# A change to a kernel

A Trainium2 kernel in raw Bass. Each change is traced through the code before it is run; then its result is given, and at the end why.

## The inputs

From the reference program:

~~~python
kernel_name = 'mk_sandwich_d2_jaxref_r4_3179f4'
~~~

The reference program's inputs, by name, type and shape:

~~~text
L0_attn_x: float32 [2, 1024, 1024]
L0_attn_Win: float32 [128, 1024]
L0_attn_bin: float32 [128]
L0_attn_ln1_w: float32 [4, 128]
L0_attn_ln1_b: float32 [4, 128]
L0_attn_phz_re: float32 [4, 128]
L0_attn_phz_im: float32 [4, 128]
L0_attn_lc_re: float32 [4, 128]
L0_attn_lc_im: float32 [4, 128]
L0_attn_sc_lin: float32 [4, 128]
L0_attn_ln2_w: float32 [4, 128]
L0_attn_ln2_b: float32 [4, 128]
L0_attn_W1: float32 [4, 512, 128]
L0_attn_b1: float32 [4, 512]
L0_attn_W2: float32 [4, 128, 512]
L0_attn_b2: float32 [4, 128]
L0_attn_lnl_w: float32 [128]
L0_attn_lnl_b: float32 [128]
L0_attn_Wout: float32 [1024, 128]
L0_attn_bout: float32 [1024]
L0_ffn_w1q: float32 [2752, 256]
L0_ffn_a1: float32 [2, 1024]
L0_ffn_b1: float32 [2752, 2]
L0_ffn_w3q: float32 [2752, 256]
L0_ffn_a3: float32 [2, 1024]
L0_ffn_b3: float32 [2752, 2]
L0_ffn_w2q: float32 [1024, 688]
L0_ffn_a2: float32 [2, 2752]
L0_ffn_b2: float32 [1024, 2]
L1_attn_Wq: float32 [1024, 1024]
L1_attn_Wkv: float32 [1024, 512]
L1_attn_Wo: float32 [1024, 1024]
L1_attn_bo: float32 [1024]
L1_ffn_W_org: float32 [1024, 1024]
L1_ffn_lora_down: float32 [8, 1024, 64]
L1_ffn_lora_up: float32 [8, 64, 1024]
L1_ffn_lora_keys: float32 [8, 128]
L1_ffn_Wq: float32 [128, 1024]
~~~

## The kernel

This version passes the check below. Parts that the changes do not touch are left out, as marked.

~~~python
from contextlib import ExitStack
import numpy as np
import concourse.bass as bass
from concourse import mybir
F32 = mybir.dt.float32
F32R = mybir.dt.float32r
ACT = mybir.ActivationFunctionType
ALU = mybir.AluOpType
AX = mybir.AxisListType.X
MUL, ADD, SUB = ALU.mult, ALU.add, ALU.subtract
NT = 16
D = 1024
EPS = 1e-5
FH = 2752
# ... lines 15 to 21 left out
class Sig:
    def __init__(self, k, name, by=1, of=None, n=0):
        self.s = of.s if of else k.ctx.enter_context(k.nc.semaphore("s_" + name))
        self.by, self.n = by, n + (of.n if of else 0)
    def __call__(self, n):
        return self.s, (self.n + n) * self.by
class Own:
# ... lines 29 to 37 left out
    def wait(self, n=None):
        self.e.wait_ge(self.s, self.n if n is None else n)
class K:
    def __init__(self, nc, ctx, io, out):
        self.nc, self.ctx, self.io, self.out = nc, ctx, io, out
# ... lines 43 to 68 left out
    def bank(self, b, n=1):
        return self.PS[:, 512 * b:512 * (b + n)]
# ... lines 71 to 75 left out
class Tail:
# ... lines 77 to 119 left out
    def stats(self, e, own, src, s, var):
        own(e.bn_stats(s[:, 0:6], src[:, 0:512]))
        own(e.bn_stats(s[:, 6:12], src[:, 512:1024]))
        own.wait()
        own(e.bn_aggr(s[:, 12:14], s[:, 0:12]))
        own.wait()
# ... lines 126 to 154 left out
    def act_y(self, e, t, y):
# ... lines 156 to 162 left out
        e.activation(self.ys[t % len(self.ys)], y, ACT.Identity, scale=s[:, 15:16], bias=s[:, 16:17]).then_inc(k.y_yn.s, 1)
# ... lines 164 to 168 left out
def load_bias(e, own, bias, ones, buf, loaded, sig):
# ... lines 170 to 172 left out
    own.wait()
    own(e.tensor_copy(bias[0:1, :], buf[0:1, :]))
    own(e.tensor_copy(bias[32:33, :], buf[32:33, :]))
    own.wait()
    e.tensor_tensor(bias[32:33, :], buf[32:33, :], bias[32:33, :].bitcast(F32), SUB).then_inc(sig.s, 1)
class StageA:
    def __init__(self, k, x_src, x_dst, xn_dst):
        self.k, self.x_src = k, x_src
        nc = k.nc
        with ExitStack() as ctx:
            def sb(name, shape, dt=F32):
                return ctx.enter_context(nc.sbuf_tensor("a_" + name, shape, dt))
# ... lines 185 to 238 left out
    def plan(self):
# ... lines 240 to 272 left out
        before = "phase", 1
# ... lines 274 to 281 left out
        for q in range(4):
            h = "h0", 2 * q + 1
            for l in range(4):
# ... lines 285 to 288 left out
                other = ("scans", q - 1, l) if q % 2 else ("scans", q + 1, l - 1) if l else None
# ... lines 290 to 372 left out
        for key, (_, _, after) in steps.items():
# ... lines 374 to 404 left out
    def sp(self, e):
        k, io, T = self.k, self.k.io, self.tail
        e.dma_start(self.xin[0][:, :], self.x_src[0:128, :]).then_inc(self.ldx[0].s, 16)
        e.dma_start(k.cst[:, :], io["cst"][:, 0:392]).then_inc(k.cst_in.s, 16)
        e.dma_start(k.maskw[:, 384:512], io["cst"][:, 392:520]).then_inc(k.cst_in.s, 16)
        e.dma_start(self.vec[:, :], io["vecs"]).then_inc(self.ldw["vec"].s, 16)
        e.dma_start(self.xin[1][:, :], self.x_src[128:256, :]).then_inc(self.ldx[1].s, 16)
        e.dma_start(self.win_in, io["winT"].rearrange("(c p) n -> p c n", p=128)).then_inc(self.ldw["win"].s, 16)
        for t in range(2, NT):
            if t >= 4:
                e.wait_ge(*self.tr(t - 3))
            e.dma_start(self.xin[t % 4][:, :], self.x_src[128 * t:128 * t + 128, :]).then_inc(self.ldx[t % 4].s, 16)
            if t == 7:
                e.dma_start(self.w1[:, :, :], io["w1T"].rearrange("l p n -> p l n")).then_inc(self.ldw["rest"].s, 16)
                for l in range(4):
                    e.dma_start(self.w2[:, l, :, :], io["w2T"][l].rearrange("(c p) n -> p c n", p=128)).then_inc(self.ldw["rest"].s, 16)
                e.dma_start(self.wout[:, :], io["woutT"]).then_inc(self.ldw["rest"].s, 16)
                e.dma_start(self.bo_in, io["bout"].partition_broadcast(64)).then_inc(self.ldw["bout"].s, 16)
        for t in range(4):
            e.wait_ge(*self.tr(13 + t))
# ... lines 425 to 468 left out
    def pe_tr(self, e, t):
# ... lines 470 to 479 left out
        m.then_inc(self.tr.s, 1)
# ... lines 481 to 494 left out
        k, T, q, c, before = self.k, self.tail, t // 4, 128 * (t % 4), self.out_before(t)
# ... lines 496 to 520 left out
    def pe_step(self, e, name, q, i):
# ... lines 522 to 535 left out
        elif name == "turn":
            e.wait_ge(*self.scale(nth["scale", q, i]))
# ... lines 538 to 541 left out
        elif name == "up":
# ... lines 543 to 548 left out
            e.matmul(k.bank(B0 + m % 2), self.w1[:, l, 128 * m:128 * m + 128], W["y"][:, :], start=True,
                     stop=True).then_inc(self.up.s, 1)
# ... lines 551 to 556 left out
    def act(self, e):
        k, T = self.k, self.tail
        own = k.mine["act"].on(e)
        for name, *at in self.order["act"]:
            if name[:2] == "b_":
                self.then.first_act(e, name, *at)
            elif name == "winh":
                e.wait_ge(*self.ldw["win"](1))
                e.copy(self.win_h[:, :, :], self.win_in).then_inc(self.winh.s, 1)
            elif name == "tanh":
                e.wait_ge(*self.rinv(2))
                e.activation(self.sm[:, 5, :], self.sm[:, 4, :], ACT.Tanh).then_inc(self.rho.s, 1)
# ... lines 569 to 582 left out
    def act_xn(self, e, t):
        s, x = self.k.small[:, t % 8, :], self.xin[t % 4]
        e.wait_ge(*self.nm(t + 1))
        e.activation(x[:, :], x[:, :], ACT.Identity, scale=s[:, 15:16], bias=s[:, 16:17]).then_inc(self.xn.s, 1)
    def act_xh(self, e, t):
        e.wait_ge(*self.tr(t + 1))
        if t >= 4 and t % 2 == 0:
            e.wait_ge(*self.wmm(t // 2 - 1))
        cols = slice(128 * (t % 2), 128 * (t % 2) + 128)
# ... lines 592 to 610 left out
    def act_step(self, e, own, name, q, i):
# ... lines 612 to 619 left out
        elif name == "affine":
# ... lines 621 to 625 left out
            e.activation(W["y"][:, :], k.bank(B0 + 1), f, scale=w, bias=b).then_inc(self.affine.s, 1)
        elif name == "hid":
            m = i % 4
            e.wait_ge(*self.up(nth["up", q, i]))
            e.activation(self.hid[q][:, m, :], k.bank(B0 + m % 2), ACT.Silu, bias=self.V("b1", i)).then_inc(self.silu.s, 1)
    def dve(self, e):
        k, T = self.k, self.tail
        own = k.mine["dve"].on(e)
# ... lines 634 to 636 left out
        for name, *at in self.order["dve"]:
# ... lines 638 to 646 left out
            elif name == "winl":
                e.wait_ge(*self.winh(1))
                e.tensor_tensor(self.win_l[:, :, :], self.win_in, self.win_h[:, :, :].bitcast(F32), SUB).then_inc(self.winl.s, 1)
# ... lines 650 to 673 left out
    def dve_xl(self, e, t):
        e.wait_ge(*self.xh(t + 1))
        cols = slice(128 * (t % 2), 128 * (t % 2) + 128)
        xh, xl = self.xT[t // 2 % 2]
        e.tensor_tensor(xl[:, :, cols], self.k.bank(self.tr_bank(t), 2).rearrange("p (c n) -> p c n", c=8),
                        xh[:, :, cols].bitcast(F32), SUB).then_inc(self.xl.s, 1)
    def phasors(self, e, own, part):
        r2, t0, z0, rinv, r, rho, c0, s0, i1, i2, t1, t2 = (self.sm[:, n, :] for n in range(12))
        if part == 0:
# ... lines 683 to 685 left out
            own.wait()
            own(e.tensor_tensor(r2, r2, t0, ADD))
            own.wait()
# ... lines 689 to 694 left out
        own.wait()
        own(e.tensor_tensor(c0, t1, z0, ADD))
        own(e.tensor_tensor(s0, self.V4("pim"), rinv, MUL))
        own.wait()
        own(e.tensor_tensor(t1, c0, self.V4("lre"), MUL))
        own(e.tensor_tensor(t2, s0, self.V4("lim"), MUL))
        own.wait()
        own(e.tensor_tensor(i1, t1, t2, SUB))
        own.wait()
        own(e.tensor_tensor(t1, s0, self.V4("lre"), MUL))
        own(e.tensor_tensor(t2, c0, self.V4("lim"), MUL))
        own.wait()
        own(e.tensor_tensor(t1, t1, t2, ADD))
        own.wait()
        own(e.tensor_scalar(i2, t1, -1.0, None, MUL))
        own.wait()
    def dve_tab_all(self, e, own, level):
# ... lines 712 to 717 left out
        sb = sn.rearrange("p (l o) -> p l o", o=1).broadcast_to([128, 4, n])
# ... lines 719 to 722 left out
        own.wait()
# ... lines 724 to 726 left out
    def square(self, e, own, cn, sn):
# ... lines 728 to 731 left out
        own.wait()
        own(e.tensor_tensor(self.sm[:, 12, :], e2, e3, SUB))
        e.tensor_scalar(self.sm[:, 13, :], t2, 2.0, None, MUL).then_inc(self.tab.s, 1)
        own.wait()
# ... lines 736 to 738 left out
    def dve_tab(self, e, own, which):
# ... lines 740 to 751 left out
        if level < 9 and l0 == 2:
            own(m)
            own.wait()
# ... lines 755 to 758 left out
    def dve_step(self, e, own, name, q, i):
# ... lines 760 to 766 left out
        elif name == "scale":
            e.wait_ge(*self.power(nth["power", q, i]))
            e.tensor_tensor(W["cs"][:, :].rearrange("p (t n) -> p t n", t=4), k.bank(B0).rearrange("p (t n) -> p t n", t=4),
                            self.vs[:, q, 4:8].rearrange("p (t o) -> p t o", o=1).broadcast_to([128, 4, 128]), MUL
                            ).then_inc(self.scale.s, 1)
# ... lines 772 to 775 left out
        elif name == "scans":
# ... lines 777 to 784 left out
            own.wait(self.cos_at[q, i])
# ... lines 786 to 791 left out
        elif name == "conv":
            own.wait(self.conv_at[q, i])
            e.wait_ge(*self.convq(nth["convq", q, i]))
            own(e.tensor_tensor(W["a1"][:, :], W["a1"][:, :], W["cs"][:, :], ADD))
            own.wait()
# ... lines 797 to 802 left out
    def pool(self, e):
        k, T = self.k, self.tail
        e.wait_ge(*k.mh(1))
        for name, *at in self.order["pool"]:
            if name[:2] == "b_":
                self.then.first_pool(e, name, *at)
            elif name == "rpow":
                e.wait_ge(*self.rinv(1))
                e.tensor_tensor(self.sm[:, 3, :], self.sm[:, 1, :], k.mhalf[:, 0:4], ALU.pow).then_inc(self.rpow.s, 1)
# ... lines 812 to 837 left out
NS = [4 * m for m in MS]
C0 = [4 * 115 * c for c in range(6)]
OVER = ((0, 1), (0, 1), (0, 1), (1, 2, 3), (2, 3), (3,))
class StageB:
    def __init__(self, k, first, x_src, xn_src, x_dst, xn_dst):
# ... lines 843 to 845 left out
        with ExitStack() as ctx:
            def sb(name, shape, dt=F32):
                return ctx.enter_context(nc.sbuf_tensor("b_" + name, shape, dt))
            with nc.sbuf_tensor("b_w13", [128, 4 * FH], F32) as w13:
# ... lines 850 to 862 left out
            with nc.sbuf_tensor("b_bx_in", [96, FH], F32) as bx_in:
# ... lines 864 to 868 left out
            with nc.sbuf_tensor("b_w2", [128, 6, 1024], F32) as w2:
# ... lines 870 to 882 left out
    def sp_w13(self, e):
        for c in range(6):
            cols = slice(4 * C0[c], 4 * C0[c] + 4 * NS[c])
            e.dma_start(self.w13[:, cols], self.k.io["w13"][:, cols]).then_inc(self.ldc.s, 16)
    def sp_bx(self, e):
        e.dma_start(self.bx_in[:, :], self.k.io["bx"]).then_inc(self.ldb.s, 16)
    def sp_a13(self, e):
        io = self.k.io
        e.dma_start(self.a13[:, :, :], io["a13T"].rearrange("(c p) n -> p c n", p=128)).then_inc(self.ldw.s, 16)
        e.dma_start(self.sel[:, :, :], io["sel"]).then_inc(self.ldw.s, 16)
    def sp_a2(self, e):
        e.dma_start(self.a2[:, :], self.k.io["a2"].partition_broadcast(128)).then_inc(self.lda.s, 16)
    def sp_w2(self, e, c):
        e.dma_start(self.w2[0:115, c, :], self.k.io["w2x"][115 * c:115 * c + 115, :]).then_inc(self.ld2.s, 16)
# ... lines 897 to 1023 left out
    def act_whi(self, e, c):
        cols = slice(4 * C0[c], 4 * C0[c] + 4 * NS[c])
        e.wait_ge(*self.ldc(6))
        e.wait_ge(*self.first.affine(max(self.first.nth["affine", q, 8] for q in OVER[c])))
        e.copy(self.w13h[:, cols], self.w13[:, cols]).then_inc(self.whi_s.s, 1)
    def act_bhi(self, e, i):
        cols = slice(920 * i, min(920 * i + 920, FH))
# ... lines 1031 to 1036 left out
        e.copy(self.bx[:, cols], self.bx_in[:, cols]).then_inc(self.bhi_s.s, 1)
    def act_w2hi(self, e, i):
# ... lines 1039 to 1046 left out
        e.copy(self.w2h[0:115, i, :], self.w2[0:115, i, :]).then_inc(self.w2hi_s.s, 1)
    def act_xt(self, e, t, hf):
# ... lines 1049 to 1052 left out
        e.copy(self.xT[:, 4 * hf:4 * hf + 4, :], self.k.bank(5).rearrange("p (c n) -> p c n", c=4)).then_inc(self.xt_s.s, 1)
    def act_usb(self, e, t):
# ... lines 1055 to 1057 left out
        e.copy(self.usb[:, :], self.k.bank(5)[:, 0:128]).then_inc(self.usb_s.s, 1)
    def act_xhi(self, e, t):
# ... lines 1060 to 1062 left out
        e.copy(self.xsh[:, t % 2, :, :], self.xs[:, :, :]).then_inc(self.xhi_s.s, 1)
    def act_low(self, e, t):
# ... lines 1065 to 1071 left out
        e.copy(self.ur[64:96, :, :], o[64:96]).then_inc(self.lowc_s.s, 1)
# ... lines 1073 to 1139 left out
        cols = slice(a, a + 2 * NS[c])
        e.wait_ge(*self.whi_s(c + 1))
        return e.tensor_tensor(self.w13l[:, cols], self.w13[:, cols], self.w13h[:, cols].bitcast(F32), SUB)
    def w2lo(self, e, i):
        e.wait_ge(*self.w2hi_s(i + 1))
        e.tensor_tensor(self.w2l[0:115, i, :], self.w2[0:115, i, :], self.w2h[0:115, i, :].bitcast(F32), SUB
                        ).then_inc(self.w2lo_s.s, 1)
    def dve_blo(self, e, i):
        cols = slice(920 * i, min(920 * i + 920, FH))
        e.wait_ge(*self.bhi_s(i + 1))
        e.tensor_tensor(self.bx[32:64, cols], self.bx_in[32:64, cols], self.bx[32:64, cols].bitcast(F32), SUB
                        ).then_inc(self.blo_s.s, 1)
    def dve_xlo(self, e, t):
        e.wait_ge(*self.xhi_s(t + 1))
        e.tensor_tensor(self.xsl[:, t % 2, :, :], self.xs[:, :, :], self.xsh[:, t % 2, :, :].bitcast(F32), SUB
                        ).then_inc(self.xlo_s.s, 1)
    def dve_low(self, e, t):
        e.wait_ge(*self.lowc_s(t + 1))
        o = self.k.bank(5)[:, 0:256].rearrange("p (v n) -> p v n", v=2)
        e.tensor_tensor(self.ux[64:96, t % 2, :, :], o[64:96], self.ur[64:96, :, :].bitcast(F32), SUB).then_inc(self.lowd_s.s, 1)
    def dve_gate(self, e, t, c):
        p = 6 * t + c
        g, up = self.g[p % 3][:, 0:NS[c]], self.k.bank(2 * (p % 2) + 1)[:, 0:NS[c]]
        e.wait_ge(*self.silu_s(p + 1))
        e.tensor_tensor(g, g, up, MUL).then_inc(self.gate_s.s, 1)
# ... lines 1165 to 1183 left out
    def dve_glo(self, e, t, i):
        e.wait_ge(*self.ghi_s(2 * t + i + 1))
        n = 4 - 2 * i
        cs = slice(4 * i, 4 * i + n)
        e.tensor_tensor(self.gfl[0:115, cs, :], self.k.bank(4)[0:115, 0:128 * n].rearrange("p (c n) -> p c n", c=n),
                        self.gfh[0:115, cs, :].bitcast(F32), SUB).then_inc(self.glo_s.s, 1)
# ... lines 1190 to 1206 left out
        own = self.k.mine["dve"].on(e)
# ... lines 1208 to 1316 left out
class StageC:
    def __init__(self, k, before, xn_src):
        self.k, self.before, self.xn_src = k, before, xn_src
        nc = k.nc
        with ExitStack() as ctx:
            def sb(name, shape, dt=F32):
                return ctx.enter_context(nc.sbuf_tensor("c_" + name, shape, dt))
            self.Q4, self.K4 = sb("Q4", [128, 12, 1024], F32R), sb("K4", [128, 8, 1024], F32R)
            with ExitStack() as early:
                self.x1l = early.enter_context(nc.sbuf_tensor("c_x1l", [128, 4, 1024], F32R))
                xin = [early.enter_context(nc.sbuf_tensor(f"c_xin{i}", [128, 1024], F32)) for i in range(2)]
# ... lines 1328 to 1330 left out
            with ExitStack() as late:
                wo7, _, wo5, wo6 = (late.enter_context(nc.sbuf_tensor(f"c_wo{c}", [128, n], F32))
# ... lines 1333 to 1338 left out
            with ExitStack() as early:
                self.wh2, self.wl2 = (early.enter_context(nc.sbuf_tensor(f"c_w{i}2", [128, 8, 128], F32R)) for i in "hl")
# ... lines 1341 to 1352 left out
        (self.given_s, self.xtr_s, self.xhi_s, self.xlo_s, self.vmm_s, self.vcp_s, self.qmm_s, self.qhi_s, self.qlo_s,
         self.whi_s, self.wlo_s, self.amax_s, self.mx_s, self.mtr_s, self.mtc_s, self.score_s, self.exp_s, self.diag_s,
         self.pair_s, self.psum_s, self.pv_s, self.sum_s, self.evv_s, self.evs_s, self.rec_s, self.mul_s, self.wo_s) = k.sigs(
            "c_", "given xtr xhi xlo vmm vcp qmm qhi qlo whi wlo amax mx mtr mtc score exp diag pair psum pv sum evv evs rec mul wo")
        self.xld = [Sig(k, "c_x", 16, s, n) for s, n in ((before.ldc, 6), (before.ldb, 1), (before.lda, 1), (before.ld2, 6))]
        self.wld = [Sig(k, f"c_wld{i}", 16) for i in range(2)]
        self.placed, self.k4 = ([Sig(k, f"c_{n}{part}", 16) for part in range(2)] for n in ("placed", "k4"))
        self.mrow = [Sig(k, f"c_mrow{i}", 16) for i in range(2)]
        self.den, self.ctx = [Sig(k, f"c_den{i}", 16) for i in range(2)], [Sig(k, f"c_ctx{i}", 16) for i in range(2)]
        self.x1st, self.x1ld = Sig(k, "c_x1st", 16), [Sig(k, f"c_x1ld{i}", 16) for i in range(2)]
        self.wod = [Sig(k, "c_wod", 16, s, n) for s, n in zip(self.x1ld + self.k4, (8, 8, 48, 48))]
# ... lines 1364 to 1403 left out
    def weight(self, n):
        io = self.k.io
        if n < 2:
            return io["wv"][:, 128 * n:128 * n + 128]
        what = JOBS[n - 1][0]
        if n == 2 or what in ("K2", "K3"):
            b = 0 if n == 2 else 1
            return io["wk"][:, 128 * b:128 * b + 128]
        j = HEADS[what % 8]
        return io["wq"][:, 128 * j:128 * j + 128]
# ... lines 1414 to 1432 left out
    def adds(o, r, piece=1):
        first = 10 * o - 4 * sum(b < o for b in BY_ROUND)
# ... lines 1435 to 1437 left out
    def summed(self, E):
        if E % 2 == 0 and E // 2 in BY_ROUND:
            return self.pv_s(6 * E + 4)
        return self.sum_s(E + 1 - sum(2 * b <= E for b in BY_ROUND))
    def sp_w(self, e, n):
        if n < len(JOBS) + 1:
            if n > 1:
                e.wait_ge(*self.wlo_s(1 if n == 2 else self.pieces(n - 1)))
            e.dma_start(self.raws.get(n, self.raw[:, :, :]), self.weight(n).rearrange("(c p) n -> p c n", p=128)).then_inc(self.wld[n % 2].s, 16)
    def sp_wo(self, e, c):
# ... lines 1448 to 1456 left out
        e.dma_start(self.wo_raw[c], self.k.io["wo"][128 * c:128 * c + 128, :]).then_inc(done.s, 16)
# ... lines 1458 to 1470 left out
    def place(self, e, n, part, heads):
        what = JOBS[n][0]
        c = slice(512 * part, 512 * part + 512)
        e.wait_ge(*self.qlo_s(2 * n + part + 1))
        if what in ("K0", "K1", "K2", "K3"):
# ... lines 1476 to 1481 left out
            for g in heads:
                j, s = 2 * g + first, slice(32 * g, 32 * g + 32)
# ... lines 1484 to 1492 left out
        for g in heads:
            q, s = 4 * (o % 3) + g, slice(32 * g, 32 * g + 32)
# ... lines 1495 to 1503 left out
    def sp_finish(self, e, E, step):
        k, den, c = self.k, self.den[E % 2], slice(512 * (E % 2), 512 * (E % 2) + 512)
# ... lines 1506 to 1550 left out
    def sp(self, e):
# ... lines 1552 to 1567 left out
        for o in range(16):
            for s in range(48):
# ... lines 1570 to 1576 left out
                for n, q in self.split_at.get(S, ()):
                    if q == 3:
                        self.sp_w(e, n + 2)
                if S in WO_IN:
                    self.sp_wo(e, WO_IN.index(S))
# ... lines 1582 to 1606 left out
    def pe_v(self, e, u):
        o = self.k.bank(4 + u % 2)[:, 0:256]
        cols = slice(128 * (u % 8), 128 * (u % 8) + 128)
# ... lines 1610 to 1621 left out
    def pe_job(self, e, n, q):
# ... lines 1623 to 1637 left out
        cols = slice(512 * part, 512 * part + 512)
# ... lines 1639 to 1661 left out
        bank = self.pe_turn(e, o, a)
# ... lines 1663 to 1666 left out
        bank = self.pe_turn(e, o, 48)
# ... lines 1668 to 1702 left out
        bank = self.pe_turn(e, *turn) if kt == 0 else self.turn_bank(*turn)
# ... lines 1704 to 1710 left out
        bank = self.pe_turn(e, *self.sum_turn(E))
# ... lines 1712 to 1753 left out
    def act_w(self, e, n):
        if n < len(JOBS) + 1:
            e.wait_ge(*self.wld[n % 2](n // 2 + 1))
            if n < 2:
                raw = self.raws.get(n, self.raw[:, :, :])
                for q in range(2):
                    m = e.copy(self.wvh[q][:, :, 128 * n:128 * n + 128], raw[:, 4 * q:4 * q + 4, :])
# ... lines 1761 to 1764 left out
            e.copy(self.w(n)[0][:, :, :], self.raw[:, :, :]).then_inc(self.whi_s.s, 1)
    def act_w4(self, e, n, q):
        if n < len(JOBS) + 1:
            e.wait_ge(*self.wld[n % 2](n // 2 + 1))
            e.wait_ge(*self.qmm_s(2 * n - 2))
            e.copy(self.wh[:, 2 * q:2 * q + 2, :], self.raw[:, 2 * q:2 * q + 2, :]).then_inc(self.whi_s.s, 1)
    def act_wo(self, e, c, q):
        n, cols = len(JOBS) + 1 + c, slice(256 * q, 256 * q + 256)
        e.wait_ge(*self.wld[n % 2](n // 2 + 1))
        e.wait_ge(*self.qmm_s(2 * len(JOBS)))
        e.copy(self.xth[:, c, cols], self.raw[:, :, :].rearrange("p c n -> p (c n)")[:, cols]).then_inc(self.whi_s.s, 1)
    def act_x(self, e, u):
        cols = slice(128 * (u % 8), 128 * (u % 8) + 128)
        e.wait_ge(*self.xtr_s(u + 1))
        e.copy((self.x1h if u < 8 else self.xth)[:, :, cols], self.k.bank(2 * (u % 2), 2).rearrange("p (c n) -> p c n", c=8)
               ).then_inc(self.xhi_s.s, 1)
    def act_v(self, e, u):
        e.wait_ge(*self.vmm_s(u + 1))
        src = self.k.bank(4 + u % 2)[:, 0:256]
        e.copy(self.V[:, u % 8, :, (u // 8 + 1) % 2:8:2, :], src.rearrange("p (b g d) -> p b g d", b=2, g=4)
               ).then_inc(self.vcp_s.s, 1)
    def act_job(self, e, n, part):
# ... lines 1787 to 1789 left out
        e.copy(self.qh[:, part, :], self.k.bank(self.job_bank(n, part))).then_inc(self.qhi_s.s, 1)
    def act_mrow(self, e, o):
# ... lines 1792 to 1794 left out
        e.copy(self.mT[o % 2][:, :], self.turn_bank(o, 48)[0:32, 0:128]).then_inc(self.mtc_s.s, 1)
    def act_x1(self, e, n):
        part, q, low = n // 8, n // 2 % 4, n % 2
        c = slice(512 * part, 512 * part + 512)
# ... lines 1799 to 1801 left out
    def act_reload(self, e, n):
        part, q, low = n // 8, n // 2 % 4, n % 2
        c = slice(512 * part, 512 * part + 512)
# ... lines 1805 to 1807 left out
    def act_exp(self, e, o, r, g):
# ... lines 1809 to 1813 left out
        if R >= 3:
# ... lines 1815 to 1821 left out
            elif (o3, r3) in LAST:
                e.wait_ge(*self.dsum_s(LAST.index((o3, r3)), g))
            elif r3 > 5 and o3 < 15 and g == 0:
                e.wait_ge(*self.psum_s(self.adds(o3, r3)))
        e.activation(self.P[:, R % 3, g, 0:hi - lo], self.k.bank(i % 3)[:, 0:hi - lo], ACT.Exp, scale=SCALE).then_inc(self.exp_s.s, 1)
    def act_evac(self, e, E, sums):
        c = slice(512 * (E % 2), 512 * (E % 2) + 512)
        if sums:
# ... lines 1830 to 1832 left out
            e.copy(self.cS[:, c], self.turn_bank(*self.sum_turn(E))).then_inc(self.evs_s.s, 1)
# ... lines 1834 to 1837 left out
        e.copy(self.cH[:, c], self.k.bank(5)).then_inc(self.evv_s.s, 1)
    def act(self, e):
# ... lines 1840 to 1861 left out
        for o in range(16):
            for s, (r, g) in enumerate(SLOTS):
# ... lines 1864 to 1875 left out
                for n, q in self.split_at.get(S, ()):
                    self.act_w4(e, n + 1, q)
                for q in range(4):
                    if S - q in WO:
                        self.act_wo(e, WO.index(S - q), q)
                if S in RELOAD:
                    self.act_reload(e, RELOAD.index(S))
# ... lines 1883 to 1887 left out
    def dve_w(self, e, n):
        if n < len(JOBS) + 1:
            e.wait_ge(*self.whi_s(n + 1))
            if n < 2:
                c = slice(128 * n, 128 * n + 128)
                raw = self.raws.get(n, self.raw[:, :, :])
                for q in range(2):
                    m = e.tensor_tensor(self.wvl[q][:, :, c], raw[:, 4 * q:4 * q + 4, :], self.wvh[q][:, :, c].bitcast(F32), SUB)
# ... lines 1896 to 1898 left out
            e.tensor_tensor(wl[:, :, :], self.raw[:, :, :], wh[:, :, :].bitcast(F32), SUB).then_inc(self.wlo_s.s, 1)
    def low_w4(self, e, n, q):
        if n < len(JOBS) + 1:
            cs = slice(2 * q, 2 * q + 2)
            e.wait_ge(*self.whi_s(self.pieces(n - 1) + q + 1))
            e.tensor_tensor(self.wl[:, cs, :], self.raw[:, cs, :], self.wh[:, cs, :].bitcast(F32), SUB).then_inc(self.wlo_s.s, 1)
    def dve_wo(self, e, c, q):
        cols = slice(256 * q, 256 * q + 256)
        e.wait_ge(*self.whi_s(self.pieces(len(JOBS) + c) + q + 1))
        e.tensor_tensor(self.xtl[:, c, cols], self.raw[:, :, :].rearrange("p c n -> p (c n)")[:, cols],
                        self.xth[:, c, cols].bitcast(F32), SUB).then_inc(self.wlo_s.s, 1)
# ... lines 1910 to 1914 left out
    def dve_last(self, e, n, g):
        o, r = LAST[n]
        kt, lo, hi = ROUNDS[r]
        cols = slice(512 - hi + lo, 512)
# ... lines 1919 to 1927 left out
    def dve_wo8(self, e, c):
# ... lines 1929 to 1933 left out
        e.tensor_tensor(self.xtl[:, c, :], raw, self.xth[:, c, :].bitcast(F32), SUB).then_inc(self.wo_s.s, 1)
    def dve_x(self, e, u):
        cols = slice(128 * (u % 8), 128 * (u % 8) + 128)
        src = self.k.bank(2 * (u % 2), 2).rearrange("p (c n) -> p c n", c=8)
        e.wait_ge(*self.xhi_s(u + 1))
        if u < 8:
            e.tensor_tensor(self.x1m[:, :, cols], src[:, 0:4, :], self.x1h[:, 0:4, cols].bitcast(F32), SUB)
            e.tensor_tensor(self.x1l[:, :, cols], src[:, 4:8, :], self.x1h[:, 4:8, cols].bitcast(F32), SUB).then_inc(self.xlo_s.s, 1)
        else:
            e.tensor_tensor(self.xtl[:, :, cols], src, self.xth[:, :, cols].bitcast(F32), SUB).then_inc(self.xlo_s.s, 1)
    def dve_job(self, e, n, part):
        e.wait_ge(*self.qhi_s(2 * n + part + 1))
        before = [(0, 0)] if (n, part) == (0, 1) else [(0, 1)] if (n, part) == (1, 0) else \
# ... lines 1947 to 1949 left out
        e.tensor_tensor(self.low(n, part), self.k.bank(self.job_bank(n, part)), self.qh[:, part, :].bitcast(F32), SUB
                        ).then_inc(self.qlo_s.s, 1)
    def dve_amax(self, e, o, a):
# ... lines 1953 to 1963 left out
        e.tensor_tensor_reduce(out=r, in0=r, in1=self.maskw[:, 512 - n:512], scale=1.0, scalar=m if lo > 0 else -3.0e38,
# ... lines 1965 to 1968 left out
    def dve(self, e):
# ... lines 1970 to 1992 left out
        for o in range(16):
            for s in range(48):
# ... lines 1995 to 2002 left out
                for n, q in self.split_at.get(S, ()):
                    if n + 1 not in POOL_W.values():
                        self.low_w4(e, n + 1, q)
                for q in range(4):
                    if S - q in WO:
                        self.dve_wo(e, WO.index(S - q), q)
# ... lines 2009 to 2011 left out
                for n in {708: [0], 712: [1], 716: [2], 720: [3], 724: [4], 747: [5], 751: [6], 757: [7], 761: [8]}.get(S, ()):
                    for g in range(4):
                        self.dve_last(e, n, g)
                if S in WO_DVE:
                    self.dve_wo8(e, 4 + WO_DVE.index(S))
# ... lines 2017 to 2021 left out
    def pool_mul(self, e, E):
        c = slice(512 * (E % 2), 512 * (E % 2) + 512)
        e.wait_ge(*self.den[E % 2](7 * (E // 2) + 7))
        e.tensor_tensor(self.cH[:, c], self.cH[:, c], self.cS[:, c], MUL).then_inc(self.mul_s.s, 1)
    def pool(self, e):
# ... lines 2027 to 2031 left out
        for o in range(16):
            for r, (kt, lo, hi) in enumerate(ROUNDS):
# ... lines 2034 to 2054 left out
                if r == 1:
                    if o > 0:
                        e.wait_ge(*self.summed(2 * o - 1))
                    for gs in (slice(0, 2), slice(2, 4)):
                        P0 = self.P[:, 12 * o % 3, gs, :]
                        e.tensor_copy(S[:, gs, 0:128], P0[:, :, 0:128])
                        e.tensor_tensor(S[:, gs, 128:512], P0[:, :, 128:512], P[:, gs, 0:384], ADD).then_inc(self.psum_s.s, 1)
                    continue
                e.wait_ge(*self.psum_s(self.adds(o, r - 1)))
                e.tensor_tensor(S[:, :, 512 - n:512], S[:, :, 512 - n:512], P[:, :, 0:n], ADD).then_inc(self.psum_s.s, 1)
# ... lines 2065 to 2070 stand in the diff
        self.k, self.before, self.xn_mid, self.x_mid = k, before, xn_mid, x_mid
        nc = k.nc
# ... lines 2073 to 2091 stand in the diff
        self.ldi = [Sig(k, f"d_ldi{i}", 16) for i in range(2)]
# ... lines 2093 to 2099 stand in the diff
    def tail(self, u):
        return self.T[u // NT], u % NT
    def sp_in(self, e, u):
        k, src = self.k, u % NT * 128
        if u >= NT + 2:
            e.wait_ge(*self.tr(u - NT - 1))
        elif u >= 2:
            e.wait_ge(*self.xlo(2 * u - 2))
        if u < NT:
            e.dma_start(self.inr[u % 2][:, :].rearrange("p (c n) -> p c n", c=8),
                        k.ctxT.rearrange("(c p) n -> p c n", p=128)[:, :, src:src + 128]).then_inc(self.ldi[u % 2].s, 16)
# ... lines 2111 to 2113 left out
        e.dma_start(self.inr[u % 2][:, :], self.xn_mid[src:src + 128, :]).then_inc(self.ldi[u % 2].s, 16)
# ... lines 2115 to 2118 left out
            e.wait_ge(*k.stx[t](first.places(last)))
            e.wait_ge(*k.x_xn(first.xn(last)))
        if u >= NT:
            first = self.T[0]
            e.wait_ge(*k.stx[t % 3](first.places(t)))
        T.sp_load(e, t)
    def sp_org(self, e, c):
# ... lines 2126 to 2131 stand in the diff
        e.wait_ge(*C.amax_s(720))
        for i in range(2):
            e.wait_ge(*C.ctx[i](8))
        self.sp_in(e, 0)
        e.dma_start(self.org[0:64, :], self.k.io["bo"].partition_broadcast(64)).then_inc(self.ldb.s, 16)
        self.sp_in(e, 1)
        self.sp_x(e, 0)
    def sp_second(self, e):
        C = self.before
        e.wait_ge(*C.score_s(768))
        e.wait_ge(*C.amax_s(768))
        self.sp_in(e, 2)
        for u in range(1, 3):
            self.sp_x(e, u)
    def sp(self, e):
        k, io = self.k, self.k.io
# ... lines 2148 to 2172 stand in the diff
        self.T[1].sp_end(e)
        e.wait_ge(*self.ldd(4))
    def pe_tr(self, e, u):
        k, t = self.k, u - NT
        e.wait_ge(*self.ldi[u % 2](u // 2 + 1))
        if t > 0:
# ... lines 2179 to 2181 left out
        m.then_inc(self.tr.s, 1)
    def pe_out(self, e, u, half):
# ... lines 2184 to 2199 left out
        for c in range(4 * half, 4 * half + 4):
            h, l = self.xh[:, c, :], self.xl[:, c, :]
            for s in range(2):
                o, cols = k.bank(2 * (u % 2) + s), slice(512 * s, 512 * s + 512)
                e.matmul(o, h, wh[:, c, cols], start=c == 0, stop=False)
                e.matmul(o, h, wl[:, c, cols], start=False, stop=False)
            for s in range(2):
                o, cols = k.bank(2 * (u % 2) + s), slice(512 * s, 512 * s + 512)
# ... lines 2208 to 2212 left out
    def pe_coef(self, e, n):
        k, b, step = self.k, n // 4, n % 4
        s = self.sm[:, b, :]
        if step == 0:
            e.wait_ge(*self.acc_s(8 * b + 8))
            if b == 1:
                e.wait_ge(*self.sum(8))
            for c in range(8):
                m = e.matmul(k.bank(6)[:, c:c + 1], self.acc[:, 128 * c:128 * c + 128], k.ones[:, 0:1], start=True, stop=True)
# ... lines 2222 to 2228 stand in the diff
        elif step == 2:
            e.wait_ge(*self.cd(5 * b + 2))
            e.matmul(k.bank(6)[0:1, 8:16], s[:, 8:9], self.keyT[:, :], start=True, stop=True).then_inc(self.cp.s, 1)
        else:
            e.wait_ge(*self.cd(5 * b + 4))
# ... lines 2234 to 2248 stand in the diff
            for half in range(2):
                self.pe_out(e, u, half)
                if u == 0 and half == 0:
                    self.before.pe_sum(e, 31)
                if half == 0 and NT <= u + 1 < 2 * NT:
                    self.pe_tr(e, u + 1)
                if (u, half) in COEFS:
                    self.pe_coef(e, COEFS.index((u, half)))
                if (u, half) in CHUNKS:
                    self.pe_chunk(e, CHUNKS.index((u, half)))
# ... lines 2259 to 2262 left out
    def act_hi(self, e, u, half):
        if u < NT:
            e.wait_ge(*self.ldi[u % 2](u // 2 + 1))
        else:
            e.wait_ge(*self.tr(u - NT + 1))
        if u > 0:
            e.wait_ge(*self.out(2 * u - 1 + half))
        e.copy(self.xh[:, 4 * half:4 * half + 4, :], self.tile_in(u, half)).then_inc(self.xhi.s, 1)
# ... lines 2271 to 2274 left out
            e.wait_ge(*k.sty[t](first.stores(last)))
        if 3 <= u < NT + 3:
            e.wait_ge(*self.acc_s(u - 2))
        T.act_y(e, t, k.bank(2 * (u % 2), 2))
    def act_exp(self, e, b):
        isq, s = float(1.0 / np.sqrt(128.0)), self.sm[0:1, b, :]
# ... lines 2281 to 2292 stand in the diff
                self.act_chunk(e, CHUNKS.index((u - 1, 1)))
            if u + 1 < 2 * NT:
                self.act_hi(e, u + 1, 0)
            if u == 0:
                self.before.act_evac(e, 31, 1)
            if u in (10, 18):
# ... lines 2299 to 2304 stand in the diff
        e.wait_ge(*self.xhi(2 * u + half + 1))
        cs = slice(4 * half, 4 * half + 4)
        e.tensor_tensor(self.xl[:, cs, :], self.tile_in(u, half), self.xh[:, cs, :].bitcast(F32), SUB).then_inc(self.xlo.s, 1)
    def dve_coef(self, e, own, n):
        k, b, step = self.k, n // 4, n % 4
        isq = float(1.0 / np.sqrt(128.0))
        s, r = self.sm[:, b, :], self.sm[0:1, b, :]
        if step == 0:
            e.wait_ge(*self.sums(b + 1))
            e.tensor_scalar(s[:, 0:8], k.bank(6)[:, 0:8], 1.0 / 1024, None, MUL).then_inc(self.cd.s, 1)
        elif step == 1:
            e.wait_ge(*self.cp(3 * b + 1))
            e.tensor_copy(s[:, 8:9], k.bank(7)[:, 0:1]).then_inc(self.cd.s, 1)
        elif step == 2:
            e.wait_ge(*self.cp(3 * b + 2))
            own(e.tensor_copy(r[:, 16:24], k.bank(6)[0:1, 8:16]))
            own.wait()
            own(e.tensor_reduce(r[:, 24:25], r[:, 16:24], AX, ALU.max))
            own.wait()
            e.tensor_scalar(r[:, 25:26], r[:, 24:25], -isq, None, MUL).then_inc(self.cd.s, 1)
            e.wait_ge(*self.ca(b + 1))
            own(e.tensor_reduce(r[:, 26:27], r[:, 32:40], AX, ADD))
            own.wait()
            own(e.reciprocal(r[:, 27:28], r[:, 26:27]))
            own.wait()
            e.tensor_scalar(r[:, 40:48], r[:, 32:40], r[:, 27:28], None, MUL).then_inc(self.cd.s, 1)
        else:
            e.wait_ge(*self.cp(3 * b + 3))
# ... lines 2333 to 2349 stand in the diff
        C = self.before
        e.wait_ge(*C.score_s(720))
        e.wait_ge(*C.amax_s(720))
        load_bias(e, self.k.mine["dve"].on(e), self.bo, self.one, self.org, self.ldb(1), self.bias)
        for half in range(2):
            self.dve_lo(e, 0, half)
    def dve(self, e):
        k = self.k
        own = k.mine["dve"].on(e)
# ... lines 2359 to 2364 stand in the diff
                T, t = self.tail(u - 1)
                e.wait_ge(*self.out(2 * u))
                T.dve_y(e, own, t, k.bank(2 * ((u - 1) % 2), 2))
                T.dve_y_nm(e, t)
            if (u - 1, 1) in COEFS:
                self.dve_coef(e, own, COEFS.index((u - 1, 1)))
            if (u - 1, 1) in CHUNKS:
                self.dve_chunk(e, CHUNKS.index((u - 1, 1)))
            if u > 0:
                T.add(e, t)
            if u + 1 < 2 * NT:
                self.dve_lo(e, u + 1, 0)
            if (u, 0) in COEFS:
# ... lines 2378 to 2383 stand in the diff
    def pool(self, e):
        k = self.k
        for u in range(2 * NT):
            T, t = self.tail(u)
            T.pool_y(e, t)
            if u == 0:
                self.before.pool_mul(e, 31)
            if u < NT:
# ... lines 2392 to 2396 left out
                if t % 8 == 0:
                    e.tensor_copy(self.acc[:, :], y).then_inc(self.acc_s.s, 1)
                else:
                    e.wait_ge(*self.acc_s(t))
                    for c in [slice(256 * q, 256 * q + 256) for q in range(4)]:
                        m = e.tensor_tensor(self.acc[:, c], self.acc[:, c], y[:, c], ADD)
                    m.then_inc(self.acc_s.s, 1)
def program(nc, io, out):
    with ExitStack() as ctx:
        k = K(nc, ctx, io, out)
        x, s = io["x"], k.scr
# ... lines 2408 to 2440 left out
def lay_out(i):
# ... lines 2442 to 2452 left out
    cols = [g["L0_attn_bin"][None]] + [g["L0_attn_" + n] for n in ("ln1_w", "ln1_b", "phz_re", "phz_im", "lc_re", "lc_im", "sc_lin", "ln2_w", "ln2_b")]
# ... lines 2454 to 2489 left out
    d["dnT"] = g["L1_ffn_lora_down"].transpose(0, 2, 1).reshape(512, D)
    d["up"] = g["L1_ffn_lora_up"].reshape(512, D)
    d["keyT"] = g["L1_ffn_lora_keys"].T
    d["lwqT"] = g["L1_ffn_Wq"].T
    return {n: np.ascontiguousarray(a) for n, a in d.items()}
def kernel(**inputs):
# ... lines 2496 to 2499 left out
    io = {n: nc.dram_tensor("in_" + n, a.shape, mybir.dt.from_np(a.dtype), kind="ExternalInput").ap()
          for n, a in arrays.items()}
    out = nc.dram_tensor("out_0", (2048, D), F32, kind="ExternalOutput").ap()
    program(nc, io, out)
    r = run(nc, [{"in_" + n: a for n, a in arrays.items()}], core_ids=[0])
    return r.results[0]["out_0"].reshape(2, 1024, D)
~~~

## The check

Each version is built for the chip and then run in the instruction-level simulator with its race detector on. The run must end, and the outputs must be finite and agree with the reference within bounds. A version can fail by a data race, a semaphore race, a deadlock, NaN or inf, wrong values, a read of memory that it has not written, or a refusal by the build. The simulator fills memory that was never written with NaN and refuses most reads of bytes that still belong to an earlier tile.

## Change 1, to the kernel above

~~~diff
--- before.py
+++ after.py
@@ -2065,6 +2065,7 @@
         self.pool_mul(e, 30)
 CHUNKS = [(11, 1)] + [(12 + n // 2, n % 2) for n in range(7)]
 CHUNKS = CHUNKS + [(u + 8, end) for u, end in CHUNKS]
+UPS = (5, 6, 7, 8)
 COEFS = [(9, 0), (9, 1), (10, 0), (10, 1), (17, 0), (17, 1), (18, 0), (18, 1)]
 class StageD:
     def __init__(self, k, first, before, x_src, x_mid, xn_mid, x_dst):
@@ -2073,19 +2074,26 @@
         with ExitStack() as ctx:
             def sb(name, shape, dt=F32):
                 return ctx.enter_context(nc.sbuf_tensor("d_" + name, shape, dt))
-            self.acc, self.wqT = sb("acc", [128, 1024]), sb("wqT", [128, 8, 128])
+            self.acc = sb("acc", [128, 1024])
+            with ExitStack() as other:
+                self.wqT = other.enter_context(nc.sbuf_tensor("d_wqT", [128, 8, 128], F32))
+            self.dnh, self.dnl = sb("dnh", [128, 4, 128], F32R), sb("dnl", [128, 4, 128], F32R)
             x1, x2 = sb("x1", [128, 1024]), sb("x2", [128, 1024])
             self.inr = [sb(f"in{i}", [128, 1024]) for i in range(2)]
             self.xh, self.xl = sb("xh", [128, 8, 128], F32R), sb("xl", [128, 8, 128], F32R)
             self.bo, self.one = sb("bo", [128, 1024], F32R), sb("one", [128, 128], F32R)
             self.org = sb("org", [128, 1024])
             self.xr = [sb("x0", [128, 1024]), x1, x2]
-            self.keyT, self.sm = sb("keyT", [128, 8]), sb("sm", [128, 2, 64])
+            self.keyT, self.sm = sb("keyT", [128, 8]), sb("sm", [128, 2, 56])
             y0 = sb("y0", [128, 1024])
             w0 = sb("wh0", [128, 8, 1024], F32R), sb("wl0", [128, 8, 1024], F32R)
-            self.dn, self.up = sb("dn", [128, 4, 1024]), sb("up", [128, 4, 1024])
+            self.uph = sb("uph", [128, 4, 1024], F32R)
+            with ExitStack() as other:
+                self.up = other.enter_context(nc.sbuf_tensor("d_up", [128, 4, 1024], F32))
+            self.upl = sb("upl", [128, 4, 1024], F32R)
             self.yr = [y0] + [sb(f"y{i}", [128, 1024]) for i in (1, 2)]
-            sb("pad", [128, 504])
+            self.dn = sb("dn", [128, 4, 128])
+            sb("pad", [128, 8])
             sb("wh1", [128, 8, 1024], F32R), sb("wl1", [128, 8, 1024], F32R)
             self.wo = before.xth, before.xtl
             self.W = [w0, self.wo]
@@ -2093,7 +2101,8 @@
         self.ldb, self.ldd, self.ldo, self.ldu = (Sig(k, "d_ld" + n, 16) for n in "bdou")
         self.bias, self.whi, self.wlo, self.xhi, self.xlo, self.out, self.sums, self.acc_s = k.sigs(
             "d_", "bias whi wlo xhi xlo out sums acc")
-        self.cd, self.cp, self.ca, self.ups, self.eff, self.sum, self.tr = (
+        self.lo2 = Sig(k, "d_lo2")
+        self.cd, self.cp, self.ca, self.hi2, self.eff, self.sum, self.tr = (
             Sig(k, "d", 1, s, NT) for s in (first.var, first.rs, first.nm, first.xn, first.tr, first.xh, first.xl))
         xs, ys = [x[:, :] for x in self.xr], [y[:, :] for y in self.yr]
         self.T = Tail(k, xs, ys, x_src, x_mid, xn_mid), Tail(k, xs, ys, x_mid, x_dst, None)
@@ -2126,6 +2135,11 @@
         if c > 0:
             e.wait_ge(*self.wlo(c))
         e.dma_start(self.org[:, :], self.k.io["worgT"][128 * (c % 8):128 * (c % 8) + 128, :]).then_inc(self.ldo.s, 16)
+    def sp_dn(self, e, c):
+        if c > 0:
+            e.wait_ge(*self.lo2(4 + c))
+        e.dma_start(self.dn[:, :, :], self.k.io["dnT"].rearrange("(j p) n -> p j n", p=128)[:, :, 128 * (c % 8):128 * (c % 8) + 128]
+                    ).then_inc(self.ldu.s, 16)
     def sp_first(self, e):
         C = self.before
         e.wait_ge(*C.score_s(720))
@@ -2148,25 +2162,28 @@
         for u in range(2 * NT + 1):
             if 0 < u < 2 * NT - 2:
                 self.sp_in(e, u + 2)
-            for a, src in {1: [(self.wqT, "lwqT")], 2: [(self.up, "up")], 3: [(self.dn, "dnT")]}.get(u, ()):
+            for a, src in {1: [(self.wqT, "lwqT")], 2: [(self.up, "up")]}.get(u, ()):
                 e.dma_start(a[:, :, :], io[src].rearrange("(c p) n -> p c n", p=128)).then_inc(self.ldd.s, 16)
             if u == 4:
                 e.dma_start(self.keyT[:, :], io["keyT"]).then_inc(self.ldd.s, 16)
+                self.sp_dn(e, 0)
             if u == 1:
                 e.wait_ge(*self.bias(1))
                 self.sp_org(e, 0)
             if (u, 0) in CHUNKS:
+                self.sp_dn(e, CHUNKS.index((u, 0)))
                 self.sp_org(e, CHUNKS.index((u, 0)))
             if u > 0:
                 T, t = self.tail(u - 1)
                 T.sp_store_x(e, t)
             if (u, 1) in CHUNKS[1:]:
+                self.sp_dn(e, CHUNKS.index((u, 1)))
                 self.sp_org(e, CHUNKS.index((u, 1)))
             if 0 < u <= NT:
                 T.sp_store_xn(e, t)
             if u == NT:
                 e.wait_ge(*self.eff(8))
-                e.dma_start(self.up[:, :, :], io["up"].rearrange("(c p) n -> p c n", p=128)).then_inc(self.ldu.s, 16)
+                e.dma_start(self.wqT[:, :, :], io["lwqT"].rearrange("(c p) n -> p c n", p=128)).then_inc(self.ldd.s, 16)
                 self.sp_x(e, NT)
             if 0 < u and u + 2 < 2 * NT and u + 2 != NT:
                 self.sp_x(e, u + 2)
@@ -2222,7 +2239,7 @@
             m.then_inc(self.sums.s, 1)
         elif step == 1:
             e.wait_ge(*self.cd(5 * b + 1))
-            e.wait_ge(*self.ldd(4))
+            e.wait_ge(*self.ldd(3 + b))
             for c in range(8):
                 m = e.matmul(k.bank(7)[:, 0:1], self.wqT[:, c, :], s[:, c:c + 1], start=c == 0, stop=c == 7)
             m.then_inc(self.cp.s, 1)
@@ -2234,15 +2251,17 @@
             e.matmul(k.bank(7)[:, 8:16], k.ones[0:1, :], s[0:1, 40:48], start=True, stop=True).then_inc(self.cp.s, 1)
     def pe_chunk(self, e, c):
         k, r = self.k, c % 8
-        if r == 0:
-            e.wait_ge(*self.ups(c // 2 + 4))
-            e.wait_ge(*self.cd(5 * (c // 8) + 5))
-        else:
+        e.wait_ge(*self.lo2(4 + c + 1))
+        if r > 0:
             e.wait_ge(*self.sum(c))
-        for q in range(2):
-            for j in range(4):
-                m = e.matmul(k.bank(6 + q), self.dn[:, j, 128 * r:128 * r + 128], self.up[:, j, 512 * q:512 * q + 512], start=j == 0,
-                             stop=j == 3)
+        for j in range(4):
+            h, l = self.dnh[:, j, :], self.dnl[:, j, :]
+            for q in range(2):
+                o, cols = k.bank(6 + q), slice(512 * q, 512 * q + 512)
+                e.matmul(o, h, self.uph[:, j, cols], start=j == 0, stop=False)
+                e.matmul(o, h, self.upl[:, j, cols], start=False, stop=False)
+            for q in range(2):
+                m = e.matmul(k.bank(6 + q), l, self.uph[:, j, 512 * q:512 * q + 512], start=False, stop=j == 3)
         m.then_inc(self.eff.s, 1)
     def pe(self, e):
         for u in range(2 * NT):
@@ -2281,12 +2300,27 @@
         e.wait_ge(*self.cd(5 * b + 3))
         e.activation(s[:, 32:40], s[:, 16:24], ACT.Exp, scale=isq, bias=s[:, 25:26]).then_inc(self.ca.s, 1)
     def act_chunk(self, e, c):
+        if c % 8 < 7:
+            self.act_dn(e, c + 1)
         e.wait_ge(*self.sum(c + 1))
         e.copy(self.W[c // 8][0][:, c % 8, :], self.org[:, :]).then_inc(self.whi.s, 1)
+    def act_up(self, e, j):
+        if j == 0:
+            e.wait_ge(*self.ldd(3))
+        e.copy(self.uph[:, j, :], self.up[:, j, :]).then_inc(self.hi2.s, 1)
+    def act_dn(self, e, c):
+        b = c // 8
+        e.wait_ge(*self.ldu(c + 1))
+        e.wait_ge(*(self.eff(c) if c % 8 else self.cd(5 * b + 5)))
+        for j in range(4):
+            m = e.activation(self.dnh[:, j, :], self.dn[:, j, :], ACT.Copy, scale=self.sm[:, b, 48 + j:49 + j])
+        m.then_inc(self.hi2.s, 1)
     def act(self, e):
         for u in range(2 * NT + 1):
             if 0 < u < 2 * NT:
                 self.act_hi(e, u, 1)
+            if u in (11, 19):
+                self.act_dn(e, u - 11)
             if u > 0:
                 self.act_y(e, u - 1)
             if (u - 1, 1) in CHUNKS:
@@ -2299,6 +2333,8 @@
                 self.act_exp(e, u // 18)
             if (u, 0) in CHUNKS:
                 self.act_chunk(e, CHUNKS.index((u, 0)))
+            if u in UPS:
+                self.act_up(e, UPS.index(u))
             if 0 < u <= NT:
                 self.T[0].act_x(e, u - 1)
     def dve_lo(self, e, u, half):
@@ -2333,17 +2369,23 @@
             ce = k.bank(7)[:, 8:16].rearrange("p (c e) -> p c e", e=2)
             own(e.tensor_copy(s[0:64, 48:52], ce[0:64, :, 0]))
             e.tensor_copy(s[64:128, 48:52], ce[64:128, :, 1]).then_inc(self.cd.s, 1)
-            own.wait()
-            e.wait_ge(*self.cd(5 * b + 5))
-            if b == 1:
-                e.wait_ge(*self.ldu(1))
-            for c in range(4):
-                e.tensor_scalar(self.up[:, c, :], self.up[:, c, :], s[:, 48 + c:49 + c], None, MUL).then_inc(self.ups.s, 1)
+    def dve_up(self, e, j):
+        e.wait_ge(*self.hi2(j + 1))
+        e.tensor_tensor(self.upl[:, j, :], self.up[:, j, :], self.uph[:, j, :].bitcast(F32), SUB).then_inc(self.lo2.s, 1)
+    def dve_dn(self, e, c):
+        e.wait_ge(*self.hi2(4 + c + 1))
+        for j in range(4):
+            s = 48 + j
+            m = e.scalar_tensor_tensor(out=self.dnl[:, j, :], in0=self.dn[:, j, :], scalar=self.sm[:, c // 8, s:s + 1],
+                                       in1=self.dnh[:, j, :].bitcast(F32), op0=MUL, op1=SUB)
+        m.then_inc(self.lo2.s, 1)
     def dve_chunk(self, e, c):
         h, l = self.W[c // 8]
         e.wait_ge(*self.ldo(c + 1))
         e.wait_ge(*self.eff(c + 1))
         e.tensor_tensor(self.org[:, :], self.org[:, :], self.k.bank(6, 2), ADD).then_inc(self.sum.s, 1)
+        if c % 8 < 7:
+            self.dve_dn(e, c + 1)
         e.wait_ge(*self.whi(c + 1))
         e.tensor_tensor(l[:, c % 8, :], self.org[:, :], h[:, c % 8, :].bitcast(F32), SUB).then_inc(self.wlo.s, 1)
     def first_dve(self, e):
@@ -2359,6 +2401,8 @@
         for u in range(2 * NT + 1):
             if 0 < u < 2 * NT:
                 self.dve_lo(e, u, 1)
+            if u in (11, 19):
+                self.dve_dn(e, u - 11)
             if u == 1:
                 self.before.dve_rec(e, 31)
             if u > 0:
@@ -2378,6 +2422,8 @@
                 self.dve_coef(e, own, COEFS.index((u, 0)))
             if (u, 0) in CHUNKS:
                 self.dve_chunk(e, CHUNKS.index((u, 0)))
+            if u in UPS:
+                self.dve_up(e, UPS.index(u))
             if 0 < u <= NT:
                 T.dve_x(e, own, t)
                 T.dve_x_nm(e, t)
~~~

### Trace

1. Hunks in order, what each alters.
- `UPS = (5, 6, 7, 8)`: four loop trips of ACT and DVE.
- Allocation: `wqT` is released and `dnh`, `dnl` follow it. `uph` is new. `up` is released and `upl` follows it. `dn` shrinks to [128, 4, 128], `sm` to 56 columns, `pad` to 8.
- Semaphores: `lo2` is new, and `ups` becomes `hi2` on the same base (`first.xn`, offset 16).
- SP: `sp_dn` streams `dn` slices on `ldu`; the whole `dn` load goes; `wqT` is reloaded at u = 16 on `ldd`.
- PE: `pe_coef` step 1 waits `ldd(3 + b)`; `pe_chunk` uses split operands in banks 6 and 7 and waits on `lo2`.
- ACT: `act_up`, `act_dn`; calls at u in (11, 19), in `act_chunk`, and at UPS.
- DVE: step 3 loses its scaling loop; `dve_up`, `dve_dn` are new, with calls at the top of u in (11, 19), in `dve_chunk`, and at UPS.

2. Space. `dn` goes from 16384 to 2048 bytes a partition, `uph` adds 16384, `pad` goes from 2016 to 32, `sm` from 512 to 448. Net: -14336 + 16384 - 1984 - 64 = 0. `dnh` plus `dnl` is 2048 + 2048 = 4096 bytes, the size of the released `wqT`; `upl` is the size of the released `up`. The tensors after `pad` therefore stay where they were if released space is reused in order. `sm` columns go to 51 at most (`48 + j`), below 56.

3. Does `upl` over `up` destroy data? `dve_up` writes `upl[:, j, :]` from `up[:, j, :]` at the same element positions, and waits `hi2(j + 1)`, after ACT has read that row. Each element is read before its own position is written. `tensor_tensor` has no 2-port split by the Trainium skill's VectorE page, so the streams run in step. `uph` is finished by the same `hi2` wait.

4. Counts on `ldd`. DMAs: `wqT` (u=1), `up` (u=2), `keyT` (u=4), then `wqT` again (u=16): four, matching the closing `e.wait_ge(*self.ldd(4))`. The first three reach 48, the value `ldd(3)` waits for. The fourth is issued after `eff(8)`, behind work that itself needed `ldd(3)`, so it cannot fill that count early.

5. Slices on `ldu`. `sp_dn(0)` is issued at u = 4. CHUNKS indices 1 to 7 are (12,0) to (15,0), index 8 is (19,1), and 9 to 15 are (20,0) to (23,0). The two SP branches give `sp_dn(1)` to `sp_dn(15)`. Each waits `lo2(4 + c)`, which is `dve_dn(c - 1)` done; that sits behind `hi2`, hence behind ACT's read too. One `dn` buffer is therefore guarded.

6. Aliases of `wqT`. The first `act_dn(0)` waits `cd(5)`, which is behind `cp(1)`, the matmuls that read `wqT`. The reload waits `eff(8)`, when PE has read the last `dnh` and `dnl`. The order of data accesses there is sound.

7. Who raises `cd(5)`, and when, relative to the consumers? In `dve_coef`, step 0 raises one, step 1 one, step 2 two (columns 25 and 40:48), and step 3 one, on `e.tensor_copy(s[64:128, 48:52], ...).then_inc(self.cd.s, 1)`. After steps 0 to 2 the count is 4, so only step 3 makes 5.

8. The trip of step 3. `COEFS` is unchanged: index 3 is (10, 1). The DVE loop runs it by `if (u - 1, 1) in COEFS: self.dve_coef(...)`, which at u = 11 tests (10, 1). So step 3 of b = 0 runs in DVE trip u = 11, after `T.dve_y` and `T.dve_y_nm`.

9. DVE trip u = 11, in program order: `dve_lo(e, 11, 1)`; then the added `if u in (11, 19): self.dve_dn(e, u - 11)`, that is `dve_dn(0)`; then `dve_y`; then `dve_coef(3)`. Could `dve_dn(0)` pass before `dve_coef(3)`? Its first line is `e.wait_ge(*self.hi2(4 + c + 1))`, that is `hi2(5)`.

10. Who raises `hi2` to 5? `act_up` raises it four times, at u = 5, 6, 7, 8. The fifth is the last activation of `act_dn(0)`, called at ACT trip u = 11. Before it stand `ldu(1)`, which the load from u = 4 satisfies, and `e.wait_ge(*(self.eff(c) if c % 8 else self.cd(5 * b + 5)))`. With c = 0, `c % 8` is 0, so it waits `cd(5)`.

11. The cycle: DVE in `dve_dn(0)` waits for `hi2(5)`; ACT in `act_dn(0)` waits for `cd(5)`; `cd(5)` is raised only by `dve_coef(3)`, later in DVE's own instruction stream. A wait stops what follows it on that engine, and the Trainium skill's PSUM page describes the VectorE queue as strict FIFO, so `dve_coef(3)` cannot overtake. Could another producer of `cd` break it? The base `first.var` is offset by 16, and all four steps are printed in full; none gives a fifth count earlier. Could the ACT side skip the wait? The expression has no other branch for c = 0.

12. The version before did not have this wait pair: the scaling ran inside step 3, directly after its own `cd` increment, and PE waited on `ups`. The same cycle would repeat at u = 19 with c = 8: `act_dn(8)` wants `cd(10)`, raised by index 7, (18, 1), run later in DVE trip 19.

13. Remaining places, briefly. `pe_chunk` opens banks 6 and 7 with `start=j == 0` on the first matmul of each, and ends on the low product at j = 3, so the group is well formed. `scalar_tensor_tensor` has all its inputs in SBUF over the full 128 partitions, so they start in one quadrant. `act_dn(c + 1)` in `act_chunk` waits `eff(c + 1)`, so PE has finished with `dnh` before it is rewritten. In `dve_chunk(c)`, `dve_dn(c + 1)` waits on an `act_dn(c + 1)` that ACT issues before its `sum(c + 1)` wait, so no cycle arises there.

14. Weighing: no data access out of order was found before trip 11, and the space balances. The cycle between `dve_dn(0)`, `act_dn(0)` and `dve_coef(3)` does not depend on the schedule, since it follows from program order on DVE and one wait on ACT. The forecast is a deadlock at u = 11, with PE also stuck at `lo2(5)` in `pe_chunk(0)`.

Verdict before the run: it deadlocks (chance of passing: 3 in 100).

### Result

The version deadlocked.

~~~text
DeadlockException: Deadlock detected!
simulate(): machine quiescent with 57 timeline(s) still parked — deadlock:
  core 0 I-12303: parked on SemWait { wait: SyncWait { sync_type: semaphore, id: 252, ant_name: Some("s_d_lo2"), wait_mode: sem_ge_imm, wait_value: Some(5), wait_reg: None }, receive_overhead_ns: 29 }
  core 0 I-12320:
~~~

## Trying a fix

Step 11 found it: I-12303's wait for 5 on s_d_lo2 matches `pe_chunk(0)` or `sp_dn(1)`, starved by `dve_dn(0)`. The message is cut at I-12320. Trip 19 likely has a further loop: `act_dn(8)` precedes `act_y(18)`, while `sp_dn(8)` follows `sp_store_x`.

~~~diff
--- before.py
+++ after.py
@@ -2320,8 +2320,8 @@
             if 0 < u < 2 * NT:
                 self.act_hi(e, u, 1)
+            if u > 0:
+                self.act_y(e, u - 1)
             if u in (11, 19):
                 self.act_dn(e, u - 11)
-            if u > 0:
-                self.act_y(e, u - 1)
             if (u - 1, 1) in CHUNKS:
                 self.act_chunk(e, CHUNKS.index((u - 1, 1)))
@@ -2402,6 +2402,4 @@
             if 0 < u < 2 * NT:
                 self.dve_lo(e, u, 1)
-            if u in (11, 19):
-                self.dve_dn(e, u - 11)
             if u == 1:
                 self.before.dve_rec(e, 31)
@@ -2417,4 +2415,6 @@
             if u > 0:
                 T.add(e, t)
+            if u in (11, 19):
+                self.dve_dn(e, u - 11)
             if u + 1 < 2 * NT:
                 self.dve_lo(e, u + 1, 0)
~~~

`dve_coef` now raises `cd(5)` and `cd(10)` before `dve_dn` waits. With `act_y` and `T.add` ahead of both calls, SP can likely store tile 18 and issue `sp_dn(8)`. PE needs the result only in its chunks at (11, 1) and (19, 1). All counts and the space total are unchanged. The main risk is a fault the deadlock hid: from `sm` onward, tensors moved by 64 bytes, and their old neighbours lie in left-out lines. Chance of passing: 77 in 100.

The patched version passed the check.

The pass confirms that the `cd` cycle is gone and that the new order runs; no version tried has shown the trip 19 loop. That loop, and so the place behind `T.add`, rests on left-out lines of `sp_store_x`. The patch cures the fault. Issuing `sp_dn(8)` before the store is another place. The 64-byte shift ends after `pad`: `wh1` and `wl1` keep their places. The patched version was not run on a chip.

## Why change 1 failed

The rule comes from the code: one instruction stream per engine, and a blocking wait whose increment, here made by ACT, needs an instruction that lies later in the waiter's own stream. Before the change, the scaling stood in step 3 behind its own `cd` increment, which protected it. The overview page gives each engine its own stream and synchronisation by semaphores alone, so a chip would hang too.

The trace in hindsight. The forecast was right. Steps 8 to 11 decided it, and they hold. The space sum in step 2 also recounts to zero, but rests on assumed reuse of released space, a doubt the patched version's pass eases without printing the addresses. Step 5 listed the `sp_dn` positions without asking whether ACT needs `ldu(9)` before SP reaches `sp_dn(8)`. The likely second cycle there was missed; the patched version avoids it by placing `act_dn(8)` behind `act_y` and `dve_dn(8)` behind `T.add`, and no run showed it on its own. Step 12's repeat at u = 19 holds for the `cd(10)` cycle (not run).

To carry over. When a wait is added or moved, follow it to its producer, and on through each wait that stands before that producer in its stream, including the DMA queue's, and check that no link lies behind the waiter in its own stream.
